# A change to a kernel

A Trainium2 kernel in raw Bass. Each change is traced through the code before it is run; then its result is given, and at the end why.

## The inputs

The reference program's inputs, by name, type and shape:

~~~text
x: float32 [64, 64, 128]
ctx_1024: float32 [64, 64, 128]
mask_BxS2_fk1: float32 [64, 64]
mask_BxS2_ik0: int32 [64, 64]
L0_xattn_Wq: float32 [128, 1024]
L0_xattn_Wk: float32 [128, 1024]
L0_xattn_Wv: float32 [128, 1024]
L0_xattn_Wo: float32 [1024, 128]
L0_ffn_rW1: float32 [128, 512]
L0_ffn_rb1: float32 [512]
L0_ffn_rW2: float32 [512, 512]
L0_ffn_rb2: float32 [512]
L0_ffn_rW3: float32 [512, 8]
L0_ffn_rb3: float32 [8]
L0_ffn_eW1: float32 [8, 128, 512]
L0_ffn_eb1: float32 [8, 512]
L0_ffn_eW2: float32 [8, 512, 128]
L0_ffn_eb2: float32 [8, 128]
L1_xattn_q_w: float32 [128, 128]
L1_xattn_q_b: float32 [128]
L1_xattn_k_w: float32 [128, 128]
L1_xattn_k_b: float32 [128]
L1_xattn_v_w: float32 [128, 128]
L1_xattn_v_b: float32 [128]
L1_ffn_kernel: bfloat16 [128, 128]
L1_ffn_input_scale: float32 [1]
L1_ffn_kernel_scale: float32 [1]
L1_ffn_bias: bfloat16 [128]
L2_xattn_Wq: float32 [128, 128]
L2_xattn_bq: float32 [128]
L2_xattn_Wk: float32 [128, 128]
L2_xattn_bk: float32 [128]
L2_xattn_Wv: float32 [128, 128]
L2_xattn_bv: float32 [128]
L2_xattn_Wo: float32 [128, 128]
L2_xattn_bo: float32 [128]
L2_ffn_router_w: float32 [8, 128]
L2_ffn_w1: float32 [8, 512, 128]
L2_ffn_b1: float32 [8, 512]
L2_ffn_w2: float32 [8, 128, 512]
L2_ffn_b2: float32 [8, 128]
L3_xattn_q_w: float32 [128, 128]
L3_xattn_q_b: float32 [128]
L3_xattn_k_w: float32 [128, 128]
L3_xattn_k_b: float32 [128]
L3_xattn_v_w: float32 [128, 128]
L3_xattn_v_b: float32 [128]
L3_xattn_o_w: float32 [128, 128]
L3_xattn_o_b: float32 [128]
L3_ffn_router_w: float32 [8, 128]
L3_ffn_experts_bias: float32 [8]
L3_ffn_w1: float32 [8, 128, 256]
L3_ffn_w3: float32 [8, 128, 256]
L3_ffn_w2: float32 [8, 256, 128]
L3_ffn_sw1: float32 [1, 128, 256]
L3_ffn_sw3: float32 [1, 128, 256]
L3_ffn_sw2: float32 [1, 256, 128]
~~~

## The kernel

This version passes the check below. Parts that the changes do not touch are left out, as marked.

~~~python
import itertools
from contextlib import ExitStack
import numpy as np
import concourse.bass as bass
from concourse import mybir
F32 = mybir.dt.float32
F32R = mybir.dt.float32r
BF16 = mybir.dt.bfloat16
U32 = mybir.dt.uint32
I32 = mybir.dt.int32
ALU = mybir.AluOpType
ACT = mybir.ActivationFunctionType
AX = mybir.AxisListType.X
P = 128
SEQ = 64
# ... lines 16 to 19 left out
PAIRS = HEADS // 2
# ... lines 21 to 62 left out
class Step:
# ... lines 64 to 67 left out
    def at(self, k, c):
        rest = k * self.off + c
        if self.i is None:
            return rest
        by = self.i * (self.stride * k)
        return by + rest if rest >= 0 else by - (-rest)
    def inside(self, n):
        return self.i is not None or 0 <= self.off < n
    def past(self, n):
        return self.i is not None or self.off >= n
    @property
    def parity(self):
# ... lines 80 to 86 left out
    at = u.at(k, c)
# ... lines 88 to 90 left out
class Core:
    def __init__(self, nc, stack, args):
        self.nc, self.stack, self.args = nc, stack, args
        self.banks = stack.enter_context(nc.psum_tensor("banks", [P, 8 * 512], F32))
        self.bank = [self.banks[:, 512 * n:512 * n + 512] for n in range(8)]
# ... lines 96 to 99 left out
        self.apart, self.half, self.var = (self.sb("norm_" + n, [P, TILES]) for n in ("apart", "half", "var"))
# ... lines 101 to 109 left out
    def sem(self, name):
        return self.stack.enter_context(self.nc.semaphore(name))
# ... lines 112 to 127 left out
FIRST_HALF, SECOND_HALF = slice(0, HALF_TILES), slice(HALF_TILES, TILES)
NEWTON_STEPS = 3
def norm_links(core, dve, tiles):
# ... lines 131 to 133 left out
    mean, rstd, apart, half, var = (v[:, tiles] for v in (core.mean, core.rstd, core.apart, core.half, core.var))
# ... lines 135 to 145 left out
    nc.vector.scalar_tensor_tensor(half, apart, 0.25, apart, ALU.mult, ALU.mult)
# ... lines 147 to 149 left out
    link(nc.vector.tensor_tensor(var, var, half, ALU.add))
    yield
    settled()
    link(nc.vector.tensor_scalar(half.bitcast(U32), var.bitcast(U32), 1, None, ALU.logical_shift_right))
# ... lines 154 to 156 left out
    link(nc.vector.tensor_scalar(rstd.bitcast(U32), half.bitcast(U32), -1.0, float(0x5F3759DF), ALU.mult, ALU.add))
    for _ in range(NEWTON_STEPS):
        yield
        settled()
        link(nc.vector.tensor_tensor(half, rstd, rstd, ALU.mult))
        yield
        settled()
        link(nc.vector.tensor_tensor(half, half, var, ALU.mult))
        yield
        settled()
        link(nc.vector.scalar_tensor_tensor(rstd, half, 1.5, rstd, ALU.add, ALU.mult))
# ... lines 168 to 175 left out
def normalize(core, u, out, rstd, sem, k=1, c=0):
    at = u.at(k, c)
    one = slice(at, at + 1) if isinstance(at, int) else bass.ds(at, 1)
    ins = core.nc.vector.tensor_scalar(out, tile_of(core.x, u, k, c), core.mean[:, one], rstd[:, one],
                                       ALU.subtract, ALU.mult)
    if sem is not None:
        ins.then_inc(sem, 1)
def allocate(core, names, stack=None):
    for group in names:
        core.groups[group] = GROUPS[group]
        core.loaded[group] = core.sem("loaded_" + group)
        core.loads[group] = DMA_INC * len(GROUPS[group])
# ... lines 188 to 206 left out
X_PIECES = [slice(0, 4), slice(4, HALF_TILES), slice(HALF_TILES, 24), slice(24, TILES)]
# ... lines 208 to 216 left out
        ins = core.nc.vector.bn_stats(core.stats[:, t], core.x[:, t])
# ... lines 218 to 220 left out
def wide_attention(core, later):
# ... lines 222 to 224 left out
    GROUP, SLOTS, MASKS, KEPT, LAG = 4, 2, 3, 3, 6
    TOK = GROUP * P
    N_GROUPS = TILES // GROUP
    with ExitStack() as stack:
# ... lines 229 to 244 left out
        top = sb("top", [P, 2, PAIRS])
# ... lines 246 to 255 left out
        scored, topped, shifted, exped, masked = sem("scored"), sem("topped"), sem("shifted"), sem("exped"), sem("masked")
# ... lines 257 to 262 left out
        s_bank, p_bank, o_bank = core.bank[0:2], core.bank[2:4], core.bank[6:8]
        t_bank, y_bank = core.bank[4], core.bank[5]
        half = lambda n: slice(SEQ * n, SEQ * n + SEQ)
# ... lines 266 to 270 left out
        inside = lambda j: 0 <= j < TILES
# ... lines 272 to 274 left out
        with nc.Block() as block:
            @block.sync
            def _(sp):
# ... lines 278 to 289 left out
                for s in range(TILES + LAG):
                    if starts_group(s):
                        g = s // GROUP
                        slot, tiles = g % SLOTS, slice(s, s + GROUP)
# ... lines 294 to 311 left out
            def _(pool):
                for s in range(TILES + LAG):
# ... lines 314 to 319 left out
                    if inside(b):
                        keys = key_mask[b // GROUP % MASKS][:].unsqueeze(2).to_broadcast([P, GROUP, 2, SEQ])
                        for h2 in range(2):
                            pool.wait_ge(exped, 2 * b + 1 + h2)
# ... lines 324 to 342 left out
            def _(dve):
# ... lines 344 to 359 left out
                def between(step, place):
# ... lines 361 to 385 left out
                    if 18 <= step < 22 and place == 3:
                        part = slice(8 * (step - 18), 8 * (step - 17))
# ... lines 388 to 392 left out
                for s in range(TILES + LAG):
# ... lines 394 to 402 left out
                    if inside(b):
                        dve.wait_ge(scored, b + 1)
                        for h2 in range(2):
                            nc.vector.tensor_reduce(top[:, h2], by_pair(s_bank[h2]), AX, ALU.max).then_inc(topped, 1)
                        if b >= KEPT:
                            dve.wait_ge(pt_made, 2 * (b - KEPT) + 2)
                        for h2 in range(2):
                            dve.wait_ge(topped, 2 * b + 1 + h2)
                            nc.vector.tensor_tensor(probs[b % KEPT][:, :, h2], by_pair(s_bank[h2]),
                                                    top[:, h2].unsqueeze(2).to_broadcast([P, PAIRS, SEQ]), ALU.subtract
                                                    ).then_inc(shifted, 1)
                    between(s, 2)
                    if inside(c):
                        dve.wait_ge(masked, 2 * c + 2)
                        by_head = probs[c % KEPT].rearrange("p f h k -> p (f h) k")
                        nc.vector.tensor_reduce(total[:].rearrange("p f h -> p (f h)"), by_head, AX, ALU.add).then_inc(summed, 1)
# ... lines 419 to 454 left out
            def _(act):
# ... lines 456 to 458 left out
                for s in range(TILES + LAG):
# ... lines 460 to 473 left out
                    if inside(d):
                        for n in range(2):
# ... lines 476 to 481 left out
                            nc.scalar.copy(heads_t[:, :, half(n)], by_pair(o_bank[n])).then_inc(ht_taken, 1)
# ... lines 483 to 501 left out
                    if inside(b):
                        for h2 in range(2):
                            act.wait_ge(shifted, 2 * b + 1 + h2)
                            nc.scalar.activation(probs[b % KEPT][:, :, h2], probs[b % KEPT][:, :, h2], ACT.Exp, scale=scale
                                                 ).then_inc(exped, 1)
# ... lines 507 to 525 left out
            def _(pe):
# ... lines 527 to 529 left out
                def project(bank, f, high, low, rows_high, rows_low, made):
                    at = slice(f * P, f * P + P)
# ... lines 532 to 539 left out
                def values(c, n):
# ... lines 541 to 549 left out
                    cols = slice(n * 512 + c // 2 % 2 * 256, n * 512 + c // 2 % 2 * 256 + 256)
                    for k in range(2):
                        tokens = slice((2 * (c % 2) + k) * P + SEQ * n, (2 * (c % 2) + k) * P + SEQ * n + P)
# ... lines 553 to 557 left out
                for s in range(TILES + LAG):
                    p, b, c, e, d = stages(s)
                    if inside(b):
                        pe.wait_ge(q_taken, 2 * b + 2)
                        pe.wait_ge(k_taken, 2 * b + 2)
                        if b >= 1:
                            pe.wait_ge(shifted, 2 * b)
                        pe.sem_inc(settled, 1)
                        rows, keys = q_t[b % 2], k_t[b % 2]
                        for t in range(GROUP):
                            for f in range(2):
                                for h2 in range(2):
                                    for n in range(2):
                                        m, at = 2 * t + f, t * P + SEQ * n
                                        ins = nc.tensor.matmul(s_bank[h2 ^ n][half(n), m * SEQ:(m + 1) * SEQ],
                                                               rows[half(h2), f, at:at + SEQ], keys[half(h2), f, at:at + SEQ],
                                                               start=True, stop=True)
                        ins.then_inc(scored, 1)
# ... lines 576 to 630 left out
                    if inside(e):
# ... lines 632 to 636 left out
                        for t in range(GROUP):
                            for f in range(2):
                                for h2 in range(2):
                                    for n in range(2):
                                        m, rows = 2 * t + f, half(h2 ^ n)
                                        block_of = t if h2 == 0 or n == 1 else (t - 1) % GROUP
                                        at = (2 * (e % 2) + f) * hd
                                        ins = nc.tensor.matmul(o_bank[n][half(h2), m * SEQ:(m + 1) * SEQ],
                                                               v[e // 2 % 2][rows, h2, block_of, at:at + hd],
                                                               probs_t[rows, m, half(n)], start=True, stop=True)
# ... lines 647 to 652 left out
def keep_warm(core, bank, n):
    moving = core.w["minus_huge"][:, 0:8].rearrange("p t k -> p (t k)")
    for _ in range(n):
        core.nc.tensor.matmul(bank[:], core.w["route_lower"][:], moving, start=True, stop=True)
DUOS = TILES // 2
def duo_of(buffer, u):
    at = u.at(2, 0)
    span = slice(at, at + 2) if isinstance(at, int) else bass.ds(at, 2)
    return buffer[:, span, :]
def narrow_attention(core, name, over_keys, masked_keys, later=(), early=True):
# ... lines 663 to 670 left out
    with ExitStack() as stack:
# ... lines 672 to 677 left out
        row_t = [sb(f"row_t{n}", [P, 2, P]) for n in range(2)]
        col_t = [sb(f"col_t{n}", [P, 2 * P]) for n in range(2)]
        col_bd = sb("col_bd", [P, 4, 2 * P])
        top = sb("top", [P, 4, 8] if over_keys else [P, 2, 32])
# ... lines 682 to 688 left out
        if masked_keys:
# ... lines 690 to 708 left out
        projected, qk_taken, spread = sem("projected"), sem("qk_taken"), sem("spread")
        mask_staged = sem("mask_staged")
        scored, topped, shifted, exped = sem("scored"), sem("topped"), sem("shifted"), sem("exped")
# ... lines 712 to 717 left out
        s_bank = core.bank[0:4]
# ... lines 719 to 726 left out
        with nc.Block() as block:
            @block.sync
            def _(sp):
                def body(s):
                    if s.inside(DUOS):
                        slot = s.off % 4
                        if s.past(4):
                            sp.wait_ge(v_made, s.at(1, -3))
                        at = s.at(2, 0)
                        part = slice(at, at + 2) if isinstance(at, int) else bass.ds(at, 2)
# ... lines 737 to 745 left out
            def _(pool):
# ... lines 747 to 761 left out
                def base(u):
                    if u.past(2):
                        pool.wait_ge(added, u.at(1, -1))
                    nc.gpsimd.tensor_tensor(based[u.parity][:], duo_of(core.x, u),
                                            constant[:].unsqueeze(1).to_broadcast([P, 2, P]), ALU.add
                                            ).then_inc(based_ready, 1)
                def spread_columns(u):
                    if masked_keys:
                        if u.past(2):
                            pool.wait_ge(scored, u.at(1, -1))
# ... lines 772 to 778 stand in the diff
                                            ).then_inc(spread, 1)
                def add_halves(u):
                    pool.wait_ge(exped, u.at(2, 2))
                    if u.past(1):
                        pool.wait_ge(summed, u.at(2, 0))
                    part = probs[u.parity][:, 0]
                    nc.gpsimd.tensor_tensor(halves[:], part[:, :, 0:SEQ // 2], part[:, :, SEQ // 2:SEQ], ALU.add
                                            ).then_inc(halved, 1)
                def scale_values(u):
                    pool.wait_ge(inverted, u.at(1, 1))
                    if u.past(2):
                        pool.wait_ge(headed, u.at(1, -1))
                    for b in range(2):
                        rows = slice(SEQ * b, SEQ * b + SEQ)
                        if b == 1:
                            pool.wait_ge(scaled, u.at(2, 1))
                        own = v_bd[u.parity][rows].rearrange("p t f x b h d -> p (t f) (x b h) d")[:, :, 2 * b:2 * b + 6:5]
                        nc.gpsimd.tensor_tensor(
                            own, v_biased[u.parity][rows].rearrange("p t (f h d) -> p (t f) h d", h=2, d=hd),
# ... lines 798 to 818 left out
            def _(dve):
# ... lines 820 to 824 left out
                if not over_keys:
                    nc.vector.memset(top[:], 0.0)
# ... lines 827 to 847 left out
                        if step == LAG + 8 and place == 0:
                            dve.wait_ge(duo_stats_made, DUOS // 2)
                        some_links(for_next, 2 if place else 1)
                    if over_keys and 3 <= step < 3 + PREPARE_LINKS and place == 1:
                        some_links(prepare, 1)
                if over_keys:
                    arrived(core, dve, "fp8", "ident")
# ... lines 855 to 868 stand in the diff
                    nc.vector.tensor_tensor(duo_of(core.x, f).rearrange(flat), y_bank[:, 256:512],
                                            based[f.parity][:].rearrange(flat), ALU.add).then_inc(added, 1)
                    duo_stats(f)
                def sums(c):
                    dve.wait_ge(exped, c.at(2, 2))
                    nc.vector.tensor_reduce(total[:, HEADS:2 * HEADS], probs[c.parity][:, 1], AX, ALU.add).then_inc(summed, 1)
                    dve.wait_ge(halved, c.at(1, 1))
                    nc.vector.tensor_reduce(total[:, 0:HEADS], halves[:], AX, ALU.add).then_inc(summed, 1)
                    dve.wait_ge(summed, c.at(2, 2))
                    if c.past(1):
                        dve.wait_ge(scaled, c.at(2, 0))
                    nc.vector.reciprocal(inverse[:], total[:]).then_inc(inverted, 1)
                def shift_down(b):
                    if b.past(2):
                        dve.wait_ge(pt_made, b.at(4, -4))
                    dve.wait_ge(topped, b.at(1, 1))
                    for t in range(2):
                        scored_part = core.banks[:, 0:4 * 512].rearrange("p (j t g k) -> p t j g k", j=4, t=2, k=SEQ)[:, t]
                        ins = nc.vector.tensor_tensor(
                            probs[b.parity][:, t].rearrange("p (j g) k -> p j g k", j=4), scored_part,
                            top[:].rearrange("p j (t g) -> p t j g", t=2)[:, t].unsqueeze(3).to_broadcast([P, 4, 4, SEQ]),
                            ALU.subtract).then_inc(shifted, 1)
                def bias_values(b):
                    dve.wait_ge(v_made, b.at(1, 1))
                    if b.past(2):
                        dve.wait_ge(scaled, b.at(2, -2))
                    nc.vector.tensor_tensor(
                        v_biased[b.parity][:], p_bank[:, 0:256].rearrange("p (t c) -> p t c", t=2),
                        w[name + "_bv"][:].unsqueeze(1).to_broadcast([P, 2, P]), ALU.add).then_inc(v_taken, 1)
                def body(s):
# ... lines 899 to 908 stand in the diff
                        if b.inside(DUOS):
                            bias_values(b)
                        return
                    if f.inside(DUOS):
                        pv = h_bank[:, 0:2 * HEADS * (hd + 1)].rearrange("p (n d) -> p n d", d=hd + 1)
                        dve.wait_ge(headed, f.at(2, 2))
# ... lines 915 to 919 left out
                        if not projects:
                            dve.wait_ge(normed, f.at(1, 1))
                            dve.wait_ge(based_ready, f.at(1, 1))
                            nc.vector.tensor_tensor(duo_of(core.x, f), heads[:], based[f.parity][:], ALU.add).then_inc(added, 1)
                            duo_stats(f)
                    if b.inside(DUOS):
                        tops(b)
# ... lines 927 to 941 left out
            def _(act):
                arrived(core, act, name)
                act.wait_ge(norm_ready, 1)
                def normalise(s):
                    if s.past(2):
                        act.wait_ge(xt_made, s.at(1, -1))
                    for t in range(2):
                        at = s.at(2, t)
                        one = slice(at, at + 1) if isinstance(at, int) else bass.ds(at, 1)
                        ins = nc.scalar.activation(xhat[s.parity][:, t], tile_of(core.x, s, 2, t), ACT.Identity,
                                                   bias=shift[:, one], scale=core.rstd[:, one])
                    ins.then_inc(xhat_ready, 1)
                def take_top(b, n):
                    rows = slice(64 * n, 64 * n + 64)
                    act.wait_ge(top_turned, b.at(2, 1 + n))
                    nc.scalar.copy(top_t[rows], top_bank[n][rows, 0:P]).then_inc(top_taken, 1)
                def body(s):
# ... lines 959 to 969 left out
                    def take_probs(t):
                        for n in range(2):
                            act.wait_ge(pt_made, c.at(4, 2 * t + n + 1))
                            if n == 0 and c.past(1):
                                act.wait_ge(headed, c.at(2, -1 + t))
                            nc.scalar.copy(probs_t[t][:, 4 * n:4 * n + 4].rearrange("p f q -> p (f q)"), pt_bank[n][:]
                                           ).then_inc(pt_taken, 1)
                    if c.inside(DUOS) and over_keys:
                        take_probs(0)
# ... lines 979 to 985 stand in the diff
                        take_top(b, 0)
                    if p.inside(DUOS):
                        nc.scalar.activation(row_t[p.parity][:].rearrange(flat), p_bank[:, 0:256], ACT.Identity,
                                             bias=w[row_b][:, 0:1]).then_inc(qk_taken, 1)
                    if a.inside(DUOS) and not over_keys:
                        act.wait_ge(headed, a.at(1, 1))
                        if a.past(1):
                            act.wait_ge(made_y, a.at(1, 0))
                        nc.scalar.copy(heads_t[:].rearrange("p t g q -> p (t g q)"), h_bank[:, 0:4 * SEQ]).then_inc(ht_taken, 1)
                    if b.inside(DUOS) and not over_keys:
                        take_top(b, 1)
                        if b.past(2):
                            act.wait_ge(headed, b.at(1, -1))
                        for n in range(2):
                            act.wait_ge(lowered, b.at(2, 1 + n))
                            nc.scalar.activation(
                                probs[b.parity][:, :, 8 * n:8 * n + 8].rearrange("p t (j g) k -> p j t (g k)", j=2),
                                core.banks[:, 1024 * n:1024 * n + 1024].rearrange("p (j t k) -> p j t k", j=2, t=2),
                                ACT.Exp, scale=scale).then_inc(exped, 1)
# ... lines 1005 to 1008 left out
                    if b.inside(DUOS):
                        if over_keys:
                            act.wait_ge(v_made, b.at(1, 1))
                            if b.past(2):
# ... lines 1013 to 1015 left out
                            for h2 in range(2):
                                rows = slice(SEQ * h2, SEQ * h2 + SEQ)
                                ins = nc.scalar.copy(
                                    v_bd[b.parity][rows, :, :, :, h2, 0:hd].rearrange("p t b f d -> p (t b f) d"),
                                    p_bank[rows, 0:256].rearrange("p (n d) -> p n d", d=hd))
                            ins.then_inc(v_taken, 1)
                        for t in range(2 if over_keys else 0):
                            act.wait_ge(shifted, b.at(2, 1 + t))
                            part = probs[b.parity][:, t].rearrange("p h k -> p (h k)")
                            nc.scalar.activation(part, part, ACT.Exp, scale=scale).then_inc(exped, 1)
                pipelined(act, DUOS, LAG, body, 4)
            @block.tensor
            def _(pe):
                arrived(core, pe, "ident", name)
                if name == "attn3":
                    nc.tensor.matmul(y_of(0), w["attn3_bv"][:], w["attn3_wo"][:], start=True, stop=True).then_inc(const_made, 1)
                arrived(core, pe, "route")
                keep_warm(core, s_bank[3], 10)
                if not over_keys:
                    pe.wait_ge(weighted, 1)
                pe.wait_ge(const_ready, 1)
                half = lambda b: slice(SEQ * b, SEQ * b + SEQ)
# ... lines 1038 to 1044 stand in the diff
                    for t in range(2):
                        out = lambda j, b: s_bank[j][half(b), t * 256:t * 256 + 256]
                        if masked_keys:
                            for b in range(2):
                                for j, r in enumerate(row_tiles):
                                    keys = mask_stage[u.parity][r, t].unsqueeze(1).to_broadcast([32, 4, SEQ])
                                    nc.tensor.matmul(out(j, b), w["batch_rows_bf"][r, half(b)], keys, start=True, stop=False)
                        for b in range(2):
# ... lines 1053 to 1060 stand in the diff
                    for j in range(2 * n, 2 * n + 2):
                        ins = nc.tensor.matmul(top_bank[n][32 * j:32 * j + 32, 0:P], top[:, n], w["ident"][:],
                                               start=True, stop=True)
                    ins.then_inc(top_turned, 1)
                def lower(u, n):
                    pe.wait_ge(top_taken, u.at(2, 1 + n))
                    for b in range(2):
                        for j in range(2 * n, 2 * n + 2):
                            r = slice(32 * j, 32 * j + 32)
                            ins = nc.tensor.matmul(s_bank[j][half(b), :], top_t[r, half(b)], w["row_pick"][r, :],
                                                   start=False, stop=True, skip_group_check=True)
# ... lines 1072 to 1077 left out
                def x_back(u):
                    pe.wait_ge(xhat_ready, u.at(1, 1))
                    if u.past(2):
                        pe.wait_ge(v_taken, u.at(1, -1))
                    if u.past(1):
                        pe.wait_ge(qk_taken, u.at(2, 0))
                    for t in range(2):
                        ins = nc.tensor.transpose(p_bank[:, t * P:(t + 1) * P], xhat[u.parity][:, t], w["ident"][:])
                    ins.then_inc(xt_made, 1)
                def probs_back(u, t):
                    pe.wait_ge(exped, u.at(2, 1 + t))
                    for n in range(2):
                        if t == 1:
                            pe.wait_ge(pt_taken, u.at(4, 1 + n))
                        elif u.past(1):
                            pe.wait_ge(pt_taken, u.at(4, -1 + n))
                        for g in range(4):
                            f = 4 * n + g
                            ins = nc.tensor.transpose(pt_bank[n][:, g * P:g * P + P],
                                                      probs[u.parity][:, t, 2 * f:2 * f + 2].rearrange("p h k -> p (h k)"),
                                                      w["ident"][:])
                        ins.then_inc(pt_made, 1)
                def outputs(u):
# ... lines 1101 to 1104 left out
                    else:
                        if u.past(1):
                            pe.wait_ge(added, u.at(1, 0))
                        for t in range(2):
                            for g in range(2):
                                for b in range(2):
                                    ins = nc.tensor.matmul(y_bank[half(b), 256 + t * P:256 + (t + 1) * P],
# ... lines 1112 to 1120 left out
                def values(u):
# ... lines 1122 to 1124 left out
                    elif u.past(1):
                        pe.wait_ge(v_taken, u.at(1, 0))
                    context = ctx[u.off % 4]
                    for t in range(2):
# ... lines 1129 to 1132 left out
                        for b in range(2):
                            for h2 in range(2):
                                at = (2 * t + b) * SEQ
                                ins = nc.tensor.matmul(p_bank[half(h2), at:at + SEQ], context[:, t, half(b)],
                                                       w[name + "_wv"][:, half(h2)], start=True, stop=True)
                    ins.then_inc(v_made, 1)
                def attend(u, t):
                    if t == 0:
                        pe.wait_ge(v_taken, u.at(1, 1))
                        if u.past(1):
# ... lines 1143 to 1146 left out
                    for n in range(2):
                        pe.wait_ge(pt_taken, u.at(4, 2 * t + n + 1))
                        for g in range(4):
                            f = 4 * n + g
                            for b in range(2):
                                at = (t * PAIRS + f) * 2 * (hd + 1)
                                ins = nc.tensor.matmul(h_bank[half(b), at:at + 2 * (hd + 1)], probs_t[t][:, f, half(b)],
                                                       v_bd[u.parity][:, t, b, f].rearrange("p h d -> p (h d)"),
                                                       start=True, stop=True)
                    ins.then_inc(headed, 1)
                def attend_over_queries(u):
                    pe.wait_ge(scaled, u.at(2, 2))
                    if u.past(1):
                        pe.wait_ge(ht_taken, u.at(1, 0))
                    for t in range(2):
                        for g in range(2):
                            for x in range(2):
                                for j in range(4):
                                    f = 4 * g + j
                                    ins = nc.tensor.matmul(
                                        h_bank[32 * j:32 * j + 32, (2 * t + g) * SEQ:(2 * t + g + 1) * SEQ],
                                        v_bd[u.parity][:, t, f, x].rearrange("p b h d -> p (b h d)"),
                                        probs[u.parity][:, t, 2 * f + x], start=(x == 0), stop=(x == 1))
# ... lines 1170 to 1176 stand in the diff
                    if p.inside(DUOS) and over_keys:
                        x_back(p)
                    if c.inside(DUOS) and over_keys:
                        probs_back(c, 0)
                    if f.inside(DUOS) and projects and over_keys:
                        outputs(f)
                    if p.inside(DUOS):
                        project(p)
                    if b.inside(DUOS) and not over_keys:
                        turn_top(b, 0)
                    if a.inside(DUOS) and not over_keys:
                        attend_over_queries(a)
                    if b.inside(DUOS) and not over_keys:
                        turn_top(b, 1)
# ... lines 1191 to 1200 stand in the diff
                        attend(c, 0)
                        probs_back(c, 1)
                    if b.inside(DUOS) and over_keys:
                        values(b)
                    if s.i is None and s.off == 2 and over_keys:
                        keep_warm(core, core.bank[5], 4)
                    if c.inside(DUOS) and over_keys:
                        attend(c, 1)
                pipelined(pe, DUOS, LAG, body, 4)
def unit_of(buffer, u):
    at = u.at(UNIT, 0)
    span = slice(at, at + UNIT) if isinstance(at, int) else bass.ds(at, UNIT)
# ... lines 1213 to 1257 left out
def fp8_product(core):
    nc, w = core.nc, core.w
    with ExitStack() as stack:
# ... lines 1261 to 1270 left out
        shifted = sem("shifted")
# ... lines 1272 to 1278 left out
        with nc.Block() as block:
            @block.vector
            def _(dve):
                def shifts(tiles):
                    nc.vector.scalar_tensor_tensor(shift[:, tiles], core.mean[:, tiles], -1.0, core.rstd[:, tiles],
                                                   ALU.mult, ALU.mult).then_inc(shifted, 1)
# ... lines 1285 to 1349 left out
            def _(act):
                act.wait_ge(shifted, 1)
                def normalise_unit(u):
                    if u == UNITS // 2:
                        act.wait_ge(shifted, 2)
# ... lines 1355 to 1394 left out
            def _(pe):
# ... lines 1396 to 1410 left out
                keep_warm(core, core.bank[4], 12)
# ... lines 1412 to 1426 left out
def sparse_experts(core, name, out=None):
# ... lines 1428 to 1435 left out
    rows = nc.dram_tensor(name + "_rows", (TOKENS, D), F32).ap()
    by_token = lambda ap: ap.rearrange("(p t) c -> p t c", p=P)
    choices = 2 * TILES
    with ExitStack() as stack:
# ... lines 1440 to 1452 left out
        before = sb("before", [P, 2, (TILES + 1) * EXPERTS], BF16)
# ... lines 1454 to 1508 left out
        with nc.Block() as block:
# ... lines 1510 to 1532 left out
            def _(dve):
# ... lines 1534 to 1556 left out
                for n2 in range(2):
                    dve.wait_ge(logits_made, UNITS // 2 * (n2 + 1))
                    made = logits_bank[n2][:].rearrange("p (t e) -> p t e", e=32)[:, :, 0:EXPERTS]
                    part = slice(TILES // 2 * n2, TILES // 2 * (n2 + 1))
# ... lines 1561 to 1565 left out
                for k in range(2):
                    if k == 1:
                        link(nc.vector.scalar_tensor_tensor(logits[:], one_hot[:, 0], MASKED, logits[:], ALU.mult, ALU.add))
                    link(nc.vector.tensor_reduce(best[:, k], logits[:], AX, ALU.max))
                    link(nc.vector.tensor_tensor(match[:], logits[:], wide(best[:, k]), ALU.is_equal))
                    link(nc.vector.tensor_tensor(match[:], match[:], per_expert(w["route_reverse"][:]), ALU.mult))
                    link(nc.vector.tensor_reduce(first[:], match[:], AX, ALU.max))
# ... lines 1573 to 1587 left out
                link(nc.vector.tensor_reduce(ends[:], sums[:], AX, ALU.add))
# ... lines 1589 to 1593 left out
                link(nc.vector.tensor_reduce(pos[:].rearrange("p (k t) -> p k t", k=2), placed[:], AX, ALU.add))
# ... lines 1595 to 1599 left out
                for q in range(UNITS):
                    g = slice(8 * q, 8 * q + 8)
# ... lines 1602 to 1619 left out
                link(nc.vector.tensor_reduce(expert_f[:], passed[:], AX, ALU.add))
# ... lines 1621 to 1654 left out
            def _(act):
# ... lines 1656 to 1671 left out
                for q in range(UNITS):
                    act.wait_ge(hot_made, 2 * q + 1)
                    g, k = slice(8 * q, 8 * q + 8), 8 * q // TILES
# ... lines 1675 to 1705 left out
            def _(pe):
# ... lines 1707 to 1731 left out
                keep_warm(core, core.bank[0], 6)
# ... lines 1733 to 1738 left out
                at = slice(0, rank_cols)
# ... lines 1740 to 1742 left out
                at = slice(rank_cols, rank_cols + EXPERTS)
# ... lines 1744 to 1746 left out
                for q in range(UNITS):
# ... lines 1748 to 1755 left out
                    keep_warm(core, core.bank[0], 10 if q == UNITS - 1 else 3)
# ... lines 1757 to 1789 left out
class Dispatch:
# ... lines 1791 to 1811 left out
    def send(self, core, pool, g, k, after):
        nc = core.nc
        tiles = slice(QUAD * g, QUAD * g + QUAD)
# ... lines 1815 to 1832 left out
def attention_into_experts(core, d, out):
# ... lines 1834 to 1847 left out
    with ExitStack() as stack:
# ... lines 1849 to 1858 left out
        row_t = [sb(f"row_t{n}", [P, 2, P]) for n in range(2)]
        col_bd = [until_back[:, 6144 + 1024 * n:7168 + 1024 * n].rearrange("p (g c) -> p g c", g=4) for n in range(2)]
        group_bias = sb("group_bias", [P, 4])
        top = sb("top", [P, 4, 8])
# ... lines 1863 to 1874 left out
        scored, topped, shifted = sem("scored"), sem("topped"), sem("shifted")
# ... lines 1876 to 1886 left out
        s_bank, pt_bank, p_bank, h_bank = core.bank[0:4], core.bank[4:6], core.bank[6], core.bank[7]
# ... lines 1888 to 1892 left out
        inside = lambda u: 0 <= u < DUOS
# ... lines 1894 to 1925 left out
        with nc.Block() as block:
            @block.sync
            def _(sp):
# ... lines 1929 to 1944 left out
                for u in range(UNITS):
                    part = slice(u * UNIT, (u + 1) * UNIT)
                    for k in range(2):
                        sp.dma_start(y_in[:, k, part], by_token(results[k * TOKENS:(k + 1) * TOKENS])[:, part]).then_inc(y_landed[u], DMA_INC)
                for u in range(UNITS):
                    sp.wait_ge(summed, u + 1)
                    part = slice(u * UNIT, (u + 1) * UNIT)
# ... lines 1952 to 2006 left out
            def _(dve):
# ... lines 2008 to 2016 left out
                def norm_part(g, part):
                    tiles = slice(QUAD * g, QUAD * g + QUAD)
                    even, odd = core.stats[:, tiles, 1], core.stats[:, tiles, 4]
                    even_sq, odd_sq = core.stats[:, tiles, 2], core.stats[:, tiles, 5]
                    mean, rstd, apart, half, var = (v[:, tiles] for v in (core.mean, core.rstd, core.apart, core.half, core.var))
# ... lines 2022 to 2035 left out
                    elif part == 4:
                        scaled(nc.vector.tensor_scalar(half.bitcast(U32), var.bitcast(U32), 1, None, ALU.logical_shift_right))
                    elif part == 5:
                        nc.vector.tensor_scalar(var, var, -0.5, None, ALU.mult)
                        scaled(nc.vector.tensor_scalar(rstd.bitcast(U32), half.bitcast(U32), -1.0, float(0x5F3759DF), ALU.mult, ALU.add))
                    elif part < 6 + 3 * NEWTON_STEPS:
                        if part % 3 == 0:
                            scaled(nc.vector.tensor_tensor(half, rstd, rstd, ALU.mult))
                        elif part % 3 == 1:
                            scaled(nc.vector.tensor_tensor(half, half, var, ALU.mult))
                        else:
                            scaled(nc.vector.scalar_tensor_tensor(rstd, half, 1.5, rstd, ALU.add, ALU.mult))
# ... lines 2048 to 2054 left out
                def choose_part(g, part):
# ... lines 2056 to 2059 left out
                    if part == 0 or part == 6:
# ... lines 2061 to 2064 left out
                        mark(nc.vector.tensor_reduce(d.best[:, k], logits[:], AX, ALU.max))
# ... lines 2066 to 2069 left out
                    elif part in (3, 9):
                        mark(nc.vector.tensor_reduce(d.first[:], d.match[:], AX, ALU.max))
# ... lines 2072 to 2151 left out
                def tops(u, banks):
                    for j in banks:
                        if j == 0:
                            dve.wait_ge(scored, u + 1)
                        nc.vector.tensor_reduce(top[:, j], s_bank[j][:].rearrange("p (n k) -> p n k", k=SEQ), AX, ALU.max
                                                ).then_inc(topped, 1)
                def shift_down(u, j):
                    if j == 0 and u >= 2:
                        dve.wait_ge(pt_made, 4 * u - 4)
                    dve.wait_ge(topped, 4 * u + 1 + j)
# ... lines 2162 to 2164 left out
                    if j == 3:
                        ins.then_inc(shifted, 1)
# ... lines 2167 to 2355 left out
            def _(act):
# ... lines 2357 to 2379 left out
                for s in range(STEPS_ALL):
# ... lines 2381 to 2396 left out
                    if inside(p):
                        act.wait_ge(projected, p + 1)
                        if p >= 2:
                            act.wait_ge(scored, p - 1)
# ... lines 2401 to 2472 left out
            def _(pe):
# ... lines 2474 to 2477 left out
                half = lambda b: slice(SEQ * b, SEQ * b + SEQ)
                def scores(u):
                    pe.wait_ge(qk_taken, 2 * u + 2)
                    if u >= 1:
                        pe.wait_ge(shifted, u)
# ... lines 2483 to 2488 left out
                    ins.then_inc(scored, 1)
# ... lines 2490 to 2503 left out
                def probs_back(u, t):
                    pe.wait_ge(shifted, u + 1)
# ... lines 2506 to 2603 left out
                for s in range(STEPS_ALL):
# ... lines 2605 to 2637 left out
                    if s == STEPS_ALL - 2:
                        pe.wait_ge(shifted, DUOS)
# ... lines 2640 to 2688 left out
class RingUses:
    def __init__(self, ring):
        self.ring, self.at = ring, {}
# ... lines 2692 to 2721 left out
    def past(self, name, key, k):
        return self.at[name, key, k] // self.ring + 1
SLOTS = 2 * CAPACITY
# ... lines 2725 to 2732 left out
def capacity_experts(core):
# ... lines 2734 to 2736 left out
    half = half_e * SLOTS
    ucols = UNIT * SLOTS
    with ExitStack() as stack:
# ... lines 2740 to 2775 left out
        with nc.Block() as block:
            @block.sync
            def _(sp):
                arrived(core, sp, "clear")
                spread = core.rows.rearrange("(n p) c -> p n c", p=P)
                each = SLOT_SPACE // P // CLEARS
                for n in range(CLEARS):
# ... lines 2783 to 2785 left out
                    sp.dma_start(spread[:, part, P:ROW].bitcast(U32), core.w["route_spare"][:, part]).then_inc(core.cleared, DMA_INC)
# ... lines 2787 to 2793 left out
            def _(dve):
                arrived(core, dve, "ident", "moe0", "moe_const")
                def normalise_unit(u):
                    if u >= 3:
                        dve.wait_ge(made[uses.bank("dispatch", u - 3, 1)], uses.past("dispatch", u - 3, 1))
# ... lines 2799 to 2805 left out
                def add_final(u):
                    dve.wait_ge(made[uses.bank("final", u, 0)], uses.past("final", u, 0))
# ... lines 2808 to 2810 left out
                    dve.wait_ge(taken[uses.bank("final", u, 0)], uses.past("final", u, 0))
                    if u < UNITS - 1:
                        some_stats(core, u * UNIT, (u + 1) * UNIT).then_inc(unit_stats_made, 1)
                def outputs(pair):
                    g, e = 2 * pair // EXPERTS, 2 * pair % EXPERTS
                    dve.wait_ge(outs_made, pair + 1)
                    if g >= 2 and e == 0:
                        last = GROUP * (g - 1) - 1
                        dve.wait_ge(made[uses.bank("output", last, 1)], uses.past("output", last, 1))
# ... lines 2820 to 2854 left out
                def select(u):
# ... lines 2856 to 2860 left out
                    if u >= 1:
                        dve.wait_ge(made[uses.bank("dispatch", u - 1, 1)], uses.past("dispatch", u - 1, 1))
# ... lines 2863 to 2865 left out
                    if u >= KEPT_SEL:
                        dve.wait_ge(made[uses.bank("weights", u - KEPT_SEL, 1)], uses.past("weights", u - KEPT_SEL, 1))
# ... lines 2868 to 2878 left out
                def split_router(u):
                    if u >= 1:
                        dve.wait_ge(made[uses.bank("router2", u - 1, 3)], uses.past("router2", u - 1, 3))
                    for f in range(nf):
                        dve.wait_ge(taken[uses.bank("router1", u, f)], uses.past("router1", u, f))
# ... lines 2884 to 2915 left out
            def _(act):
                arrived(core, act, "moe0")
                def bank_of(name, key, k):
                    act.wait_ge(made[uses.bank(name, key, k)], uses.past(name, key, k))
# ... lines 2920 to 2931 left out
                def rows(name, u, out):
                    for g in range(2):
                        bank = bank_of(name, u, g)
                        nc.scalar.copy(out[g][0:half, :], bank[0:half, :]).then_inc(taken[uses.bank(name, u, g)], 1)
# ... lines 2936 to 2985 left out
            def _(pe):
# ... lines 2987 to 2991 left out
                def wait_taken(name, key, k):
                    pe.wait_ge(taken[uses.bank(name, key, k)], uses.past(name, key, k))
# ... lines 2994 to 3093 left out
                        nc.tensor.matmul(small[:, 0:UNIT * EXPERTS], w["earlier"][:], chosen[:].rearrange("p t e -> p (t e)"),
                                         start=True, stop=True).then_inc(placed, 1)
# ... lines 3096 to 3135 left out
def program(nc, args, out):
    with ExitStack() as stack:
        core = Core(nc, stack, args)
        small = ["const", "attn1", "moe_const", "route", "dispatch", "fp8", "attn2", "attn3"]
        allocate(core, ["ident"] + small)
        core.rows, core.cleared = nc.dram_tensor("moe3_rows", (SLOT_SPACE, ROW), F32).ap(), core.sem("moe3_cleared")
# ... lines 3142 to 3156 left out
        core.results2 = nc.dram_tensor("moe2_results", (FILLED * P, D), F32).ap()
        core.slot2, core.weight2 = core.sb("moe2_slot", [P, 2, TILES], U32), core.sb("moe2_weight", [P, 2, TILES])
# ... lines 3159 to 3214 left out
    earlier = (token[:, None] // SEQ == token[None, :] // SEQ) & (token[:, None] < token[None, :])
# ... lines 3216 to 3271 left out
~~~

## The check

Each version is built for the chip and then run in the instruction-level simulator with its race detector on. The run must end, and the outputs must be finite and agree with the reference within bounds. A version can fail by a data race, a semaphore race, a deadlock, NaN or inf, wrong values, a read of memory that it has not written, or a refusal by the build. The simulator fills memory that was never written with NaN and refuses most reads of bytes that still belong to an earlier tile.

## Change 1, to the kernel above

~~~diff
--- before.py
+++ after.py
@@ -772,7 +772,7 @@
                         nc.gpsimd.tensor_copy(mask_stage[u.parity][:], duo_of(w["minus_huge"], u)).then_inc(mask_staged, 1)
                     pool.wait_ge(qk_taken, u.at(2, 2))
                     if u.past(1):
-                        pool.wait_ge(scored, u.at(1, 0))
+                        pool.wait_ge(scored, u.at(1, 0) if over_keys else u.at(2, 0))
                     shape = [P, 4, 2 * P]
                     nc.gpsimd.tensor_tensor(col_bd[:], col_t[u.parity][:].unsqueeze(1).to_broadcast(shape),
                                             w["group_mask"][:].unsqueeze(2).to_broadcast(shape), ALU.mult
@@ -855,14 +855,12 @@
                     prepare = prepare_product(core, dve, prepare_parts, prepare_link)
                 def tops(u):
                     dve.wait_ge(scored, u.at(1, 1))
-                    if over_keys:
-                        nc.vector.tensor_reduce(top[:].rearrange("p j n -> p (j n)"), core.banks[:, 0:4 * 512].rearrange("p (n k) -> p n k", k=SEQ),
-                                                AX, ALU.max).then_inc(topped, 1)
-                        return
-                    for n in range(2):
-                        nc.vector.tensor_reduce(top[:, n, 0:16],
-                                                core.banks[:, 1024 * n:1024 * n + 1024].rearrange("p (n k) -> p n k", k=SEQ),
-                                                AX, ALU.max, negate=True).then_inc(topped, 1)
+                    nc.vector.tensor_reduce(top[:].rearrange("p j n -> p (j n)"), core.banks[:, 0:4 * 512].rearrange("p (n k) -> p n k", k=SEQ),
+                                            AX, ALU.max).then_inc(topped, 1)
+                def half_tops(u, n):
+                    dve.wait_ge(scored, u.at(2, 1 + n))
+                    nc.vector.tensor_reduce(top[:, n, 0:16], core.banks[:, 1024 * n:1024 * n + 1024].rearrange("p (n k) -> p n k", k=SEQ),
+                                            AX, ALU.max, negate=True).then_inc(topped, 1)
                 def take_outputs(f):
                     dve.wait_ge(made_y, f.at(1, 1))
                     dve.wait_ge(based_ready, f.at(1, 1))
@@ -899,10 +897,12 @@
                     f, a, c, b, p = stages(s)
                     between(s.off, 0)
                     if not over_keys:
+                        if b.inside(DUOS):
+                            half_tops(b, 0)
                         if f.inside(DUOS):
                             take_outputs(f)
                         if b.inside(DUOS):
-                            tops(b)
+                            half_tops(b, 1)
                         if c.inside(DUOS):
                             sums(c)
                         between(s.off, 1)
@@ -979,7 +979,7 @@
                     if p.inside(DUOS):
                         act.wait_ge(projected, p.at(1, 1))
                         if p.past(2):
-                            act.wait_ge(scored, p.at(1, -1))
+                            act.wait_ge(scored, p.at(1, -1) if over_keys else p.at(2, -2))
                         nc.scalar.activation(col_t[p.parity][:], p_bank[:, 256:512], ACT.Identity, bias=w[col_b][:, 0:1]
                                              ).then_inc(qk_taken, 1)
                     if b.inside(DUOS) and not over_keys:
@@ -1038,7 +1038,7 @@
                 def scores(u):
                     pe.wait_ge(spread, u.at(1, 1))
                     if u.past(1):
-                        pe.wait_ge(shifted if over_keys else exped, u.at(2, 0))
+                        pe.wait_ge(shifted, u.at(2, 0))
                     if masked_keys:
                         pe.wait_ge(mask_staged, u.at(1, 1))
                     row_tiles = [slice(32 * j, 32 * j + 32) for j in range(4)]
@@ -1053,8 +1053,19 @@
                             for j, r in enumerate(row_tiles):
                                 at = t * P + SEQ * b
                                 ins = nc.tensor.matmul(out(j, b), row_t[u.parity][r, t, half(b)], col_bd[r, :, at:at + SEQ],
-                                                       start=not masked_keys and (over_keys or t == 0), stop=over_keys,
-                                                       skip_group_check=not over_keys)
+                                                       start=not masked_keys, stop=True)
+                    ins.then_inc(scored, 1)
+                def half_scores(u, n):
+                    if n == 0:
+                        pe.wait_ge(spread, u.at(1, 1))
+                    if u.past(1):
+                        pe.wait_ge(exped, u.at(2, -1 + n))
+                    for t in range(2):
+                        for b in range(2):
+                            for j in range(2 * n, 2 * n + 2):
+                                r, at = slice(32 * j, 32 * j + 32), t * P + SEQ * b
+                                ins = nc.tensor.matmul(s_bank[j][half(b), t * 256:t * 256 + 256], row_t[u.parity][r, t, half(b)],
+                                                       col_bd[r, :, at:at + SEQ], start=(t == 0), stop=False, skip_group_check=True)
                     ins.then_inc(scored, 1)
                 def turn_top(u, n):
                     pe.wait_ge(topped, u.at(2, 1 + n))
@@ -1170,7 +1181,7 @@
                     ins.then_inc(headed, 1)
                 def body(s):
                     f, a, c, b, p = stages(s)
-                    if b.inside(DUOS):
+                    if b.inside(DUOS) and over_keys:
                         scores(b)
                     if f.inside(DUOS) and over_keys and projects:
                         heads_back(f)
@@ -1191,10 +1202,14 @@
                         lower(b, 0)
                         lower(b, 1)
                         values(b)
+                    if p.inside(DUOS) and not over_keys:
+                        half_scores(p, 0)
                     if a.inside(DUOS) and not over_keys:
                         outputs(a)
                     if s.inside(DUOS) and not over_keys:
                         x_back(s)
+                    if p.inside(DUOS) and not over_keys:
+                        half_scores(p, 1)
                     if s.i is None and s.off == 1:
                         keep_warm(core, s_bank[3], 4)
                     if c.inside(DUOS) and over_keys:
~~~

### Trace

**Step 1. Hunks in order.**
- Pool `spread_columns`: the `scored` wait becomes `u.at(2, 0)` when not `over_keys`. It guards `col_bd`.
- DVE: `tops` keeps only the over-keys form. A new `half_tops(u, n)` reads banks 2n and 2n+1, writes `top[:, n, 0:16]`, waits `scored` 2u+1+n and increments `topped`.
- DVE body: `half_tops(b, 0)` comes before `take_outputs(f)`, and `half_tops(b, 1)` after it.
- ACT: the wait before `col_t` becomes `p.at(2, -2)`.
- PE `scores`: now over-keys only, waiting `shifted`. A new `half_scores(u, n)` writes `s_bank[2n:2n+2]`, waits `spread` (n = 0 only) and `exped` 2u-1+n, and increments `scored` once per half.
- PE body: `scores(b)` runs only over keys. Otherwise `half_scores(p, 0)` stands after `values(b)`, and `half_scores(p, 1)` after `x_back(s)`, just before `keep_warm(core, s_bank[3], 4)`.

**Step 2. Stage offsets.** `stages` is left out, but the PE waits fix the offsets. When not `over_keys`, `x_back(s)` waits `qk_taken` at `u.at(2, 0)` = 2s, which means both takes of unit s-1. Those need `project(s-1)`, which precedes `x_back(s)` on the in-order PE queue only if p is at least s-1. `project(p)` stands before `x_back(s)` in the body and needs `xhat` of unit p transposed, so p is not s itself. Hence p = s-1. Likewise `x_back` waits `v_taken` `u.at(1, -1)`, unit s-2, supplied by `values(b)` earlier in the body, while b trails p; so b = s-2. Scores for unit u used to be issued at step u+2 and now are issued at step u+1.

**Step 3. Counts of `scored`.** There are now two increments per unit, both on PE, whose matmuls complete in program order.
- Pool, unit 1: waits 2, so both halves of unit 0 have read `col_bd`. Unit 5: waits 10, units 0 to 4. The last unit has the same form.
- ACT, unit 2: waits 2·2-2 = 2, so unit 0 is done with parity 0 of `col_t`; `row_t` is written later on the same queue. Unit 5: waits 8, units 0 to 3, which includes unit 3 of that parity.
- DVE, unit 0: waits 1 then 2. Unit 5: waits 11 then 12.

The masked branch still waits `scored` `u.at(1, -1)`, and `half_scores` has no mask matmuls. Would a masked call over queries lose its mask? The calls are left out. The old masked branch issued `start=True` for t = 1 in the same bank, clearing t = 0's written bits before `lower` accumulates, so that combination was already unusable. The counts agree.

**Step 4. Do the halves respect the previous unit's readers?** For unit 1, `half_scores(1, 0)` waits `exped` 1. The first ACT exp of unit 0 reads `core.banks[:, 0:1024]`, banks 0 and 1, exactly those written. Half 1 waits `exped` 2, the exp of banks 2 and 3. `half_tops(0, n)` precedes those exps through `topped`, `top_turned`, `top_taken` and `lowered`. Unit 0 has no earlier unit to wait for.

`top[:, 0]` is rewritten by `half_tops(b, 0)` after `scored` 2b+1, whose PE producer follows `turn_top(b-1, 0)` and `turn_top(b-1, 1)` on the queue. That closes the reuse of `top`.

**Step 5. Written bits.** In bank j, t = 0 uses `start=True` for partitions 0-63 and 64-127. Under the Trainium skill's PSUM page, that clears the bank on the written quadrants. t = 1 then finds its columns' bits clear and overwrites, and `lower` with `start=False` adds. Row tile 32j writes only bank j, so two row tiles never share a bank. Operands and shapes match the old loops.

**Step 6. Can the earlier issue deadlock?** At step s, PE runs `project(p)`, `turn_top(b, 0)`, `attend_over_queries(a)`, `turn_top(b, 1)`, the two lowers and `values(b)`, then waits `spread` p+1. Pool needs `qk_taken` 2p+2. ACT gives it after `take_top(b, 0)`, which needs only `turn_top(b, 0)`. The `exped` wait needs `lowered` of b, already issued. On DVE, `take_outputs(f)` needs `made_y` from the preceding step's `outputs`. Pool's body order is left out; none of its printed waits names something PE issues after `half_scores(p, 0)` in the same step. No cycle appears in the printed lines.

**Step 7. Neighbours of the added instructions on PE.** Directly after `half_scores(p, 1)` stands:

`if s.i is None and s.off == 1:`
`    keep_warm(core, s_bank[3], 4)`

It is not limited to `over_keys`. At peeled step 1, p = 0 by step 2. Is bank 3 still free then? In the old order, unit 0's scores were issued at step 2, after these matmuls, and their `start=True` overwrote the rubbish. Now step 1 runs `half_scores(0, 0)`, `x_back(1)`, then `half_scores(0, 1)`, which writes banks 2 and 3 and lifts `scored` to 2, and then four warming matmuls. Each writes `bank[:]`: 128 partitions, 8·64 = 512 columns, the whole of bank 3, with `start=True`.

**Step 8. Who reads bank 3 meanwhile?** DVE's `half_tops(0, 1)` waits `scored` `u.at(2, 1 + n)` = 2, then reads columns 1024 to 2047, banks 2 and 3. `scored` reaches 2 when the last matmul of `half_scores(0, 1)` completes. `keep_warm` waits on nothing and increments nothing, so nothing orders its four writes against this read. The PSUM page says a TensorE write and a VectorE access to one bank and quadrant at once is a collision, and that the hardware does not arbitrate. DVE may still be in `half_tops(0, 0)` when `scored` reaches 2, which moves the read but adds no order.

Even if every warming matmul landed first, bank 3 would hold the product of `route_lower` and `minus_huge` in place of unit 0's scores, and `lower` would add to that. Wrong values therefore lie behind the race.

**Step 9. Remaining places.** The opening `keep_warm(core, s_bank[3], 10)` precedes all scores on PE and is overwritten by `start=True`. The step-2 one is over-keys only and uses bank 5. Neither is affected.

**Step 10. Weighing.** The semaphore arithmetic, buffer reuse and written bits hold. Moving unit 0's scores ahead of the step-1 warming matmuls leaves writes to bank 3 unordered with the DVE maximum over the same bank. That lack of order exists on every schedule, so the race detector should meet it before the output comparison would show the corrupted scores. The forecast is a data race on PSUM bank 3.

Verdict before the run: it fails with a data race (chance of passing: 4 in 100).

### Result

The version failed with a data race.

~~~text
PsumBankConflict: PSUM bank conflict (core 0): DVE READ(banks) and the earlier PE WRITE(banks) both use PSUM bank 3, partitions 0-31, and nothing orders them: the earlier instruction is PE instruction #6036 and engine DVE is only synchronized with PE instructions through #6032.
Prior Instruction I-13447 :  PE Matmult out=[dt.float32@banks_set+1536:[[4096, 128], [1, 512]]] in=[dt.bfloat16@minus_huge_set:[[2048, 128], [1, 512]], dt.bfloat16@route_lower_sb_set:[[128, 128], [1, 128]]] start_tensor_calc=True stop_tensor_calc=True tile_size=(128, 128) tile_position=(0, 0) 
Current Instruction I-12686 : DVE TensorReduce wait:S[attn2_scored]>=2 out=[dt.float32@attn2_top_set+32:[[64, 128], [1, 16]]] in=[dt.float32@banks_set+1024:[[4096, 128], [64, 16], [1, 64]]] op=AluOpType.max axis=AxisListType.X negate=True  update:S[attn2_topped]++1
~~~

## Trying a fix

Steps 7 and 8 found this: PE #6036 is the last of the four `keep_warm` matmuls on `banks+1536`, bank 3, and DVE's `attn2_scored >= 2` covers PE only through #6032. The warming must precede `half_scores(0, 1)`, whose increment then covers it and whose `start=True` overwrites it.

~~~diff
--- before.py
+++ after.py
@@ -1209,8 +1209,8 @@
                     if s.inside(DUOS) and not over_keys:
                         x_back(s)
+                    if s.i is None and s.off == 1:
+                        keep_warm(core, s_bank[3], 4)
                     if p.inside(DUOS) and not over_keys:
                         half_scores(p, 1)
-                    if s.i is None and s.off == 1:
-                        keep_warm(core, s_bank[3], 4)
                     if c.inside(DUOS) and over_keys:
                         attend(c, 0)
~~~

At step 1 the warming writes reach bank 3 before `half_scores(0, 1)`, so `scored` 2 covers them. `half_tops(0, 0)` reads only banks 0 and 1, and `start=True` at t = 0 clears bank 3's bits. Over keys the order is unchanged, and no count moves. The remaining risk is a fault hidden behind this first race, likely only in Pool's or ACT's left-out body order; the printed waits show no cycle. Chance of passing: 88 in 100.

The patched version passed the check.

The pass confirms that nothing else in change 1 fails this check, the left-out Pool and ACT body order included; the patched version was not run on a chip. The patch cures the fault: the same four matmuls fill bank 3, now before the scores that overwrite them. It gives up no part of the change; at step 1 `half_scores(0, 1)` queues behind the warming. The printed lines show no other place to mend.

## Why change 1 failed

The rule that decides the case is the message's, and the Trainium skill's PSUM page agrees: TensorE and VectorE on one bank and quadrant are not arbitrated, so a semaphore must order them. Before the change, unit 0's scores came after these matmuls on PE, so DVE's wait covered them. A chip would be harmed: PE order alone lets the late warming overwrite bank 3 before `lower` adds to it, even without a collision.

The trace in hindsight. The forecast was right, and steps 7 and 8 decided it.

Step 2 inferred the left-out `stages` from waits; a DVE wait for `attn2_scored` >= 2 that meets the step-1 warming agrees with unit 0 at step 1. Step 6 left Pool's order open, and the patched version's pass settles it for the simulator. Step 3's remark on masked calls over queries rests on calls that are left out. The wrong values named behind the race were never seen on their own, since the race ended that run; the patched version's outputs agree with the reference.

To carry over. When work that fills a PSUM bank is moved earlier on PE, check every other TensorE write to that bank that it now precedes, fillers such as `keep_warm` included. The consumer's wait no longer covers such a write; where the two share a quadrant of the bank, order the write after the last consumer, issue it before the work again, or send it to another bank.
